# A change to a kernel

A Trainium2 kernel in raw Bass. Each change is traced through the code before it is run; then its result is given, and at the end why.

## The inputs

The reference program's inputs, by name, type and shape:

~~~text
x: float32 [8, 128, 256]
ctx_2048: float32 [8, 128, 256]
mask_BxSxS2_ff0: float32 [8, 128, 128]
mask_BxS2_bk0: bool [8, 128]
g_xattn: float32 [4]
g_ffn: float32 [4]
L0_xattn_ssm_kernel: float32 [16, 256]
L0_xattn_D: float32 [16]
L0_ffn_router_w: float32 [32, 256]
L0_ffn_e_bias: float32 [32]
L0_ffn_W_gate: float32 [32, 256, 128]
L0_ffn_W_up: float32 [32, 256, 128]
L0_ffn_W_down: float32 [32, 128, 256]
L0_ffn_shared_gate: float32 [256, 256]
L0_ffn_shared_up: float32 [256, 256]
L0_ffn_shared_down: float32 [256, 256]
L1_xattn_Wq: float32 [256, 256]
L1_xattn_bq: float32 [256]
L1_xattn_Wkv: float32 [256, 512]
L1_xattn_bkv: float32 [512]
L1_xattn_Wp: float32 [256, 256]
L1_xattn_bp: float32 [256]
L1_ffn_router_w: float32 [16, 256]
L1_ffn_router_bias: float32 [16]
L1_ffn_Wu: float32 [16, 256, 128]
L1_ffn_Wg: float32 [16, 256, 128]
L1_ffn_Wd: float32 [16, 128, 256]
L1_ffn_Su: float32 [1, 256, 256]
L1_ffn_Sg: float32 [1, 256, 256]
L1_ffn_Sd: float32 [1, 256, 256]
L2_xattn_Wq: float32 [256, 256]
L2_xattn_bq: float32 [256]
L2_xattn_Wk: float32 [256, 256]
L2_xattn_bk: float32 [256]
L2_xattn_Wv: float32 [256, 256]
L2_xattn_bv: float32 [256]
L2_ffn_gate_w: float32 [1024, 256]
L2_ffn_gate_b: float32 [1024]
L2_ffn_val_w: float32 [1024, 256]
L2_ffn_val_b: float32 [1024]
L2_ffn_out_w: float32 [256, 1024]
L2_ffn_out_b: float32 [256]
L3_ffn_Wg: float32 [256, 8]
L3_ffn_w1: float32 [8, 256, 1024]
L3_ffn_w2: float32 [8, 1024, 256]
~~~

## The kernel

This version passes the check below. Parts that the changes do not touch are left out, as marked.

~~~python
from contextlib import ExitStack
import concourse.bass as bass
from concourse import mybir
P = 128
NT = 8
T = P * NT
D = 256
DC = D // P
LN_EPS = 1e-5
MAGIC = 12582912.0
F32 = mybir.dt.float32
BF16 = mybir.dt.bfloat16
F16 = mybir.dt.float16
# ... lines 14 to 17 left out
AX = mybir.AxisListType
ARENA = 25 * 1024
WRING = 10 * 1024
class Chain:
    def __init__(self, eng, sem):
        self.eng, self.sem, self.n = eng, sem, 0
# ... lines 24 to 26 left out
    def wait(self):
        self.eng.wait_ge(self.sem, self.n)
    def step(self, ins):
        self.mark(ins)
        self.wait()
def build(nc, A, out):
    ctx = ExitStack()
    sems = {}
    def sem(name):
        if name not in sems:
            sems[name] = ctx.enter_context(nc.semaphore(name))
        return sems[name]
    def sb(name, shape, dt=F32):
        return ctx.enter_context(nc.sbuf_tensor(name, shape, dt))
    with ctx:
        psum = ctx.enter_context(nc.psum_tensor("psum", [P, 8 * 512], F32))
        bank = [psum[:, i * 512:(i + 1) * 512] for i in range(8)]
# ... lines 44 to 50 left out
        minus_base = sb("minus_base", [P, P], F16)
        identh = sb("identh", [P, P], F16)
# ... lines 53 to 64 left out
        class Region:
# ... lines 66 to 84 left out
            def f16(self, *shape):
                v = self.bf16(*shape)
                return v.bitcast(F16)
# ... lines 88 to 133 left out
        def evacuate_T(act, dst, blocks, ready, k):
            for half in range(2):
                for c in range(DC):
                    act.wait_ge(blocks, 4 * k + 2 * half + c + 1)
                    nc.scalar.copy(dst[:, c, half * 512:(half + 1) * 512], bank[2 * half + c][:]).then_inc(ready, 1)
# ... lines 139 to 170 left out
        def l0x_scalar(act):
# ... lines 172 to 176 left out
            def copy_cTr():
                for half in range(2):
                    for c in range(DC):
                        act.wait_ge(sem("cTr_blocks"), 2 * half + c + 1)
                        nc.scalar.copy(cTr[:, c, half * 512:(half + 1) * 512], bank[4 + 2 * half + c]).then_inc(sem("cTr_ready"), 1)
# ... lines 182 to 236 left out
        def l0x_vector(dve, seq):
            ln_vector(dve, seq, 0)
            dve.wait_ge(sem("xnT_ready"), 4)
            for h in range(H0):
# ... lines 241 to 250 left out
                nc.vector.tensor_reduce(
                    z.rearrange("p c (b s) -> p (c b) s", b=NT)[:, :, h * HD0:(h + 1) * HD0],
                    prod[:, s].rearrange("p c (b j i) -> p (c b) j i", b=NT, j=HD0),
                    AX.X, ALU.add).then_inc(sem("z_ready"), 1)
# ... lines 255 to 268 left out
        class Moe:
# ... lines 270 to 300 left out
            def sem(self, what):
                return sem(f"moe_{what}")
            def wait(self, eng, what, n):
                eng.wait_ge(self.sem(what), n + self.before.get(what, 0))
# ... lines 305 to 328 left out
            def slots_vector(self, dve, seq, ps):
# ... lines 330 to 349 left out
                seq.step(nc.vector.tensor_reduce(self.kweight, self.match, AX.X, ALU.add))
# ... lines 351 to 378 left out
            def rows_scalar(self, act):
                n = 0
                for g0 in range(0, self.blocks, 4):
                    for c in range(DC):
                        self.wait(act, "rowsT_blocks", n + 1)
                        w = min(4, self.blocks - g0) * P
                        nc.scalar.copy(self.rowsT[:, c, g0 * P:g0 * P + w], bank[2 + n % 2][:, 0:w]).then_inc(self.sem("rowsT_ready"), 1)
# ... lines 386 to 416 left out
        class Dense:
# ... lines 418 to 421 left out
            def sem(self, what):
                return sem(f"dense_{what}")
            def wait(self, eng, what, n):
                per_chunk = 4 if what in ("down_done", "x_added") else 2
                eng.wait_ge(self.sem(what), n + per_chunk * self.earlier)
# ... lines 427 to 509 left out
        before = sb("before", [P, P], BF16)
# ... lines 511 to 616 left out
        def l0f_scalar(act):
# ... lines 618 to 623 left out
            with act.Fori(0, E0 // RING0) as it:
                for s in range(RING0 + 2):
# ... lines 626 to 631 left out
                    if s >= 2:
                        act.wait_ge(sem("block_down_done"), e - 1)
                        nc.scalar.copy(y0[0:C0, bass.ds(e - 2, 1), :].rearrange("p o d -> p (o d)"), bank[2 + s % 2][0:C0, 0:D])\
# ... lines 635 to 638 left out
        def l0f_vector(dve, seq):
# ... lines 640 to 660 left out
            seq.step(nc.vector.tensor_scalar(mval[:, :, 0:E0], mval[:, :, 0:E0], 0.0, None, ALU.add))
            top_mask(seq, mval, mtop, mrep, E0, K0, moe0.sel)
            nc.vector.tensor_copy(moe0.selb, moe0.sel).then_inc(moe0.sem("sel_ready"), 1)
            seq.step(nc.vector.tensor_tensor(moe0.weight, moe0.sel, scores0, ALU.mult))
            seq.step(nc.vector.tensor_reduce(wsum, moe0.weight, AX.X, ALU.add))
            seq.step(nc.vector.tensor_scalar(wsum, wsum, 1e-20, None, ALU.add))
            seq.step(nc.vector.reciprocal(wsum, wsum))
            seq.step(nc.vector.scalar_tensor_tensor(moe0.weight, moe0.weight, 2.5, bcast(wsum, 2, E0), ALU.mult, ALU.mult))
            moe0.slots_vector(dve, seq, bank[5])
            shared0.vector(dve, seq)
            l1x_values_vector(dve, seq)
            seq.step(nc.vector.memset(exp_h, 0.0))
            moe0.wait(dve, "rowsT_ready", (moe0.blocks + 3) // 4 * DC)
            with dve.Fori(0, E0 // RING0) as it:
                def slots(s):
                    nc.vector.tensor_copy(exp_x[:, s % 4], moe0.rowsT[:, :, bass.ds((it * RING0 + s) * C0, C0)]).then_inc(sem("exp_x_ready"), 1)
                slots(0)
                slots(1)
                for s in range(RING0 + 1):
                    e = it * RING0 + s
                    if s + 2 < RING0:
                        slots(s + 2)
                    if s < RING0:
                        dve.wait_ge(sem("block_silu_done"), e + 1)
                        if s >= 2:
                            dve.wait_ge(sem("block_h_turned"), e - 1)
                        nc.vector.tensor_tensor(exp_h[0:C0, s % 2, :], exp_s[0:C0, s % 2, :], bank[s % 2][0:C0, P:2 * P], ALU.mult)\
                          .then_inc(sem("block_h_ready"), 1)
                    if s:
                        dve.wait_ge(sem("block_h_turned"), e)
                        if s >= 3:
                            dve.wait_ge(sem("block_down_done"), e - 2)
                        nc.vector.tensor_copy(exp_hT[:, (s - 1) % 2, :], bank[4 + (s - 1) % 2][:, 0:C0]).then_inc(sem("block_hT_ready"), 1)
            combine0_vector(dve, seq)
        def top_mask(seq, val, top8, rep, n, k, mask):
            for t in range(NT):
                seq.mark(nc.vector.max(top8[:, t, :], val[:, t, 0:n]))
            seq.wait()
            seq.step(nc.vector.memset(top8[:, :, k:8], NONE))
            for t in range(NT):
                seq.mark(nc.vector.match_replace(rep[:, t, :], top8[:, t, :], val[:, t, :], TAKEN))
            seq.wait()
            seq.step(nc.vector.tensor_scalar(mask, rep[:, :, 0:n], TAKEN, None, ALU.is_equal))
        NB3 = 31
        block_no = sb("block_no", [1, NB3])
        H2, HD2 = 16, 16
        ROWS = 64
        LN255 = 5.541263545158426
        wq2 = sb("wq2", [P, DC, D])
        wkv2 = sb("wkv2", [P, DC, 2 * D])
        wp2 = sb("wp2", [P, DC, D])
        bqk2 = sb("bqk2", [P, 2, D])
        bv2 = sb("bv2", [P, DC])
        sv2 = sb("sv2", [P, DC])
        isv2 = sb("isv2", [P, DC])
        r = Region(arena, ARENA)
        kT2 = r.bf16(H2 // 2, T)
        v2 = r.f16(NT * D).rearrange("p (t d) -> p t d", t=NT)
        am2 = r.f32(NT * H2)
        s2 = r.f32(NT * H2)
        is2 = r.f32(NT * H2)
        zs2 = r.f32(H2, NT)
        rz2 = r.f32(H2, NT)
        nmax2 = r.f32(H2 * NT)
        bias2 = r.f32(H2 * NT)
        qz2_words = arena[:, r.at:r.at + H2 // 2 * T].rearrange("p (a n) -> p a n", a=2)
        qz2 = r.bf16(2, H2 // 2, T)
        rv = Region(wring, 10 * 1024)
        rv.at = RING0 * 768
        vT2 = rv.f32(DC, T)
        vi2 = rv.bf16(DC, T)
        amk2 = rv.f32(NT * H2)
        sk2 = rv.f32(NT * H2)
        isk2 = rv.f32(NT * H2)
        rv = Region(wring, RING0 * 768)
        kf2 = rv.f32(NT, D)
        ka2 = rv.bf16(NT, H2, ROWS)
        overlay = r.at
        qf2 = r.f32(NT, D)
        qa2 = r.bf16(NT, H2, ROWS)
# ... lines 741 to 747 stand in the diff
        rT2 = [r.f16(T) for _ in range(RSLOTS2)]
        o2 = xn[:]
        oT2 = Region(arena, ARENA).f32(DC, T)
        def bf(i):
            return bank[i].bitcast(BF16)
        def turned_by_tensor(n):
            return n % 4 == 3
        def tensor_turns(n):
            return sum(turned_by_tensor(m) for m in range(n))
        def scores_at(n):
            a = 2 * (n % SRING2)
            return psum[:, a * 512:a * 512 + T]
        GH2 = 512 // (NT * HD2)
        def l1x_sync(sp):
            sp.wait_ge(sem("small_consts"), 4)
            for dst, src in ((wq2[:], A["l1_wq"].rearrange("(c p) n -> p c n", p=P)),
                             (wkv2[:], A["l1_wkv"].rearrange("(c p) n -> p c n", p=P)),
                             (wp2[:], A["l1_wp"].rearrange("(c p) n -> p c n", p=P)),
                             (bqk2[:, 0, :], A["l1_bq"].rearrange("(o n) -> o n", o=1).to_broadcast([P, D])),
                             (bqk2[:, 1, :], A["l1_bkv"][0:D].rearrange("(o n) -> o n", o=1).to_broadcast([P, D])),
                             (bv2[:], A["l1_bv"]),
                             (bp2[0:1, :], A["l1_bp"].rearrange("(o n) -> o n", o=1))):
                sp.dma_start(dst, src).then_inc(sem("l1x_loaded"), 16)
        L1X_LOADS = 16 * 7
        def l1x_gpsimd(pool):
            nc.gpsimd.memset(minus_base[:], -HALF_BASE).then_inc(sem("small_consts"), 1)
            nc.gpsimd.memset(identh[:], 0.0).then_inc(sem("small_consts"), 1)
            pool.wait_ge(sem("small_consts"), 8)
            nc.gpsimd.affine_select(out=identh[:], in_=identh[:], compare_op=ALU.not_equal, fill=1.0, base=0,
                                    pattern=[[-1, P]], channel_multiplier=1).then_inc(sem("small_consts"), 1)
            nc.gpsimd.iota(block_no[:], pattern=[[1, NB3]], base=0, channel_multiplier=0,
                           allow_small_or_imprecise_dtypes=True).then_inc(sem("small_consts"), 1)
            moe0.wait(pool, "added", NT * K0)
            nc.gpsimd.memset(qa2.rearrange("p t h r -> p (t h) r")[:, :, 3 * HD2:ROWS], 0.0).then_inc(sem("pads2_ready"), 1)
            pool.wait_ge(sem("pads2_ready"), 1)
            nc.gpsimd.memset(qz2_words[ROWS:P, 0], 0.0).then_inc(sem("pads2_ready"), 1)
# ... lines 784 to 790 stand in the diff
                if n >= RSLOTS2:
                    if turned_by_tensor(n - RSLOTS2):
                        pool.wait_ge(sem("rT2_blocks"), tensor_turns(n - RSLOTS2 + 1))
# ... lines 794 to 802 stand in the diff
        def l1x_turn_sync(sp, n):
            sp.wait_ge(sem("r2_ready"), n + 1)
            if n >= RSLOTS2:
                sp.wait_ge(sem("values2_done"), n - RSLOTS2 + 1)
            sp.dma_start_transpose(rT2[n % RSLOTS2].rearrange("p (j q) -> p j q", j=NT), r2[n % RSLOTS2])\
              .then_inc(sem(f"rT2_ready{n % RSLOTS2}"), 16)
        def pair_copied(eng, n):
            eng.wait_ge(sem("qkT2_ready"), n + 1)
            if n >= H2 // 2:
                eng.wait_ge(sem("qT2_ready"), n + 1 - H2 // 2)
        def l1x_values_tensor(pe):
            pe.wait_ge(sem("l1x_loaded"), L1X_LOADS)
            for f in range(DC):
                for half in range(2):
                    for c in range(DC):
                        last = nc.tensor.matmul(bank[2 * f + half], wkv2[:, c, D + f * P:D + (f + 1) * P],
                                                cT[:, c, half * 512:(half + 1) * 512], start=(c == 0), stop=(c == DC - 1))
                    last.then_inc(sem("v2_done"), 1)
            pe.wait_ge(sem("vf2_ready"), 4)
        def l1x_tensor(pe):
            def project(first, src, w):
                for t in range(NT):
                    for c in range(DC):
                        last = nc.tensor.matmul(bank[first + t // 2][:, t % 2 * D:(t % 2 + 1) * D], src[:, c, t * P:(t + 1) * P],
                                                w[:, c, :], start=(c == 0), stop=(c == DC - 1))
                    if t % 2:
                        last.then_inc(sem("qk2_done"), 1)
            def turn_pairs(src, numbers):
                for n in numbers:
                    if n >= 4:
                        pair_copied(pe, n - 4)
                    for t in range(NT):
                        last = nc.tensor.transpose(bf(4 + n % 4)[:, t * P:(t + 1) * P],
                                                   src[:, t, 2 * (n % 8):2 * (n % 8) + 2, :].rearrange("p a b -> p (a b)"), identb[:])
                    last.then_inc(sem("qkT2_blocks"), 1)
            project(4, cT, wkv2[:, :, 0:D])
            pe.wait_ge(sem("ka2_ready"), 1)
            turn_pairs(ka2, range(4))
            ln_tensor(pe, 2)
            pe.wait_ge(sem("xnT_ready"), 12)
            project(0, xnT, wq2[:])
            turn_pairs(ka2, range(4, H2 // 2))
            pe.wait_ge(sem("qkf2_ready"), 8)
            for t in range(NT):
                for c in range(DC):
                    last = nc.tensor.transpose(bf(t // 4)[:, (t % 4 * DC + c) * P:(t % 4 * DC + c + 1) * P],
                                               vi2[:, c, t * P:(t + 1) * P], identb[:])
                if t % 4 == 3:
                    last.then_inc(sem("v2_blocks"), 1)
            pe.wait_ge(sem("pads2_ready"), 1)
            pe.wait_ge(sem("qa2_ready"), 2)
            turn_pairs(qa2, range(H2 // 2, H2))
            pe.wait_ge(sem("v2_ready"), 2)
            pe.wait_ge(sem("pads2_ready"), 3)
            pair_copied(pe, H2 - 1)
            def scores(n):
                h, t = n // NT, n % NT
                if n >= SRING2:
                    pe.wait_ge(sem("e2_ready"), n - SRING2 + 1)
                for half in range(2):
                    last = nc.tensor.matmul(bank[2 * (n % SRING2) + half], qz2[:, h % 2, h // 2, t * P:(t + 1) * P],
                                            kT2[:, h // 2, half * 512:(half + 1) * 512], start=True, stop=True)
                last.then_inc(sem("scores2_done"), 1)
# ... lines 866 to 872 stand in the diff
            def values(n):
                h, t = n // NT, n % NT
                g = h // GH2
                turned2(pe, n)
                if t == 0 and h % GH2 == 0 and g:
                    pe.wait_ge(sem("o2_ready"), g)
                dst = bank[6][:, (h % GH2 * NT + t) * HD2:(h % GH2 * NT + t + 1) * HD2]
                for j in range(NT):
                    of_block = v2[:, j, h * HD2:(h + 1) * HD2]
                    nc.tensor.matmul(dst, rT2[n % RSLOTS2][:, j * P:(j + 1) * P], of_block, start=(j == 0), stop=False)
                    last = nc.tensor.matmul(dst, minus_base[:], of_block, start=False, stop=(j == NT - 1))
                last.then_inc(sem("values2_done"), 1)
            U = H2 * NT
            pe.wait_ge(sem("small_consts"), 9)
            for n in range(U + LAG2):
                if n < U:
                    scores(n)
                if TURN_LAG2 <= n < U + TURN_LAG2 and turned_by_tensor(n - TURN_LAG2):
                    turn(n - TURN_LAG2)
                if n >= LAG2:
                    values(n - LAG2)
            pe.wait_ge(sem("o2_ready"), H2 // GH2)
            pe.wait_ge(sem("small_consts"), 6)
            transpose_T(pe, o2, sem("oT2_blocks"))
            pe.wait_ge(sem("oT2_ready"), 4)
            for t in range(NT):
                ps = bank[4 + t // 2][:, t % 2 * D:(t % 2 + 1) * D]
                nc.tensor.matmul(ps, first_row[:], bp2[:], start=True, stop=False)
                for c in range(DC):
                    last = nc.tensor.matmul(ps, oT2[:, c, t * P:(t + 1) * P], wp2[:, c, :], start=False, stop=(c == DC - 1))
                if t % 2:
                    last.then_inc(sem("proj2_done"), 1)
        def l1x_values_scalar(act):
            act.wait_ge(sem("l1x_loaded"), L1X_LOADS)
            for f in range(DC):
                for half in range(2):
                    act.wait_ge(sem("v2_done"), 2 * f + half + 1)
                    nc.scalar.activation(vT2[:, f, half * 512:(half + 1) * 512], bank[2 * f + half], ACT.Identity,
                                         bias=bv2[:, f:f + 1]).then_inc(sem("vf2_ready"), 1)
        def l1x_scalar(act):
            kd = kf2.rearrange("p t (h d) -> p (t h) d", h=H2)
            ka = ka2.rearrange("p t h r -> p (t h) r")
            for i in range(2):
                act.wait_ge(sem("kd2_ready"), i + 1)
                nc.scalar.copy(ka[:, :, i * HD2:(i + 1) * HD2], kd).then_inc(sem("ka2_high"), 1)
            def copy_pairs(numbers):
                for n in numbers:
                    act.wait_ge(sem("qkT2_blocks"), n + 1)
                    if n < H2 // 2:
                        nc.scalar.copy(kT2[:, n, :], bf(4 + n % 4)).then_inc(sem("qkT2_ready"), 1)
                    else:
                        nc.scalar.copy(qz2[0:ROWS, 0, n % 8, :], bf(4 + n % 4)[0:ROWS]).then_inc(sem("qkT2_ready"), 1)
            ln_scalar(act, 2, lambda: copy_pairs(range(4)))
            copy_pairs(range(4, H2 // 2))
            for b in range(2):
                act.wait_ge(sem("v2_blocks"), b + 1)
                nc.scalar.copy(v2[:, 4 * b:4 * b + 4, :].rearrange("p t d -> p (t d)"), bf(b)).then_inc(sem("v2_ready"), 1)
            copy_pairs(range(H2 // 2, H2))
            def exp(n):
                h, t = n // NT, n % NT
                act.wait_ge(sem("bias2_ready"), n + 1)
                if n >= ESLOTS2:
# ... lines 935 to 951 stand in the diff
                    nc.scalar.activation(oT2[:, c, half * 512:(half + 1) * 512], bank[2 * half + c], ACT.Copy,
                                         scale=sv2[:, c:c + 1]).then_inc(sem("oT2_ready"), 1)
        def l1x_values_vector(dve, seq):
            dve.wait_ge(sem("vf2_ready"), 4)
            seq.step(nc.vector.tensor_reduce(sv2[:], vT2, AX.X, ALU.max, apply_absolute_value=True))
            seq.step(nc.vector.tensor_scalar(sv2[:], sv2[:], 1.0 / 127.0, 1e-8, ALU.mult, ALU.max))
            seq.step(nc.vector.reciprocal(isv2[:], sv2[:]))
            for c in range(DC):
                seq.mark(nc.vector.tensor_scalar(vT2[:, c, :], vT2[:, c, :], isv2[:, c:c + 1], MAGIC, ALU.mult, ALU.add))
            seq.wait()
            nc.vector.tensor_scalar(vi2, vT2, MAGIC, None, ALU.subtract).then_inc(sem("vi2_ready"), 1)
        def take2(dve, seq, j, dst, first, n, banks=4):
            for b in range(banks):
                dve.wait_ge(sem("qk2_done"), n + b + 1)
                seq.mark(nc.vector.tensor_tensor(dst[:, 2 * b:2 * b + 2, :], bank[first + b].rearrange("p (a d) -> p a d", a=2),
                                                 bcast(bqk2[:, j, :], 1, 2), ALU.add))
            seq.wait()
            nc.vector.engine_nop().then_inc(sem("qkf2_ready"), banks)
        def steps2(seq, src, am, s, inv, scale):
            seq.step(nc.vector.tensor_reduce(am, src.rearrange("p t (h d) -> p (t h) d", h=H2), AX.X, ALU.max, apply_absolute_value=True))
            seq.step(nc.vector.tensor_scalar(s, am, scale / 127.0, 1e-8, ALU.mult, ALU.max))
            seq.step(nc.vector.reciprocal(inv, s))
            if scale != 1.0:
                seq.step(nc.vector.tensor_scalar(inv, inv, scale, None, ALU.mult))
        def times2(src, by):
            v3 = src.rearrange("p t (h d) -> p (t h) d", h=H2)
            return nc.vector.tensor_tensor(v3, v3, bcast(by, 2, HD2), ALU.mult)
        def round2(src):
            flat = src.rearrange("p t d -> p (t d)")
            return nc.vector.tensor_scalar(flat, flat, MAGIC, MAGIC, ALU.add, ALU.subtract)
        def combine0_vector(dve, seq):
            k3 = kf2.rearrange("p t (h d) -> p (t h) d", h=H2)
            ka = ka2.rearrange("p t h r -> p (t h) r")
            def part(i):
                dve.wait_ge(sem("ka2_high"), i + 1)
                dve.wait_ge(sem("kd2_ready"), i + 1)
                return nc.vector.tensor_tensor(k3 if i == 0 else ka[:, :, 2 * HD2:3 * HD2], k3,
                                               ka[:, :, i * HD2:(i + 1) * HD2], ALU.subtract)
            meanwhile = (
                (2, lambda: seq.mark(nc.vector.memset(ka[:, :, 3 * HD2:ROWS], 0.0))),
                (4, lambda: take2(dve, seq, 1, kf2, 4, 0)),
                (8, lambda: steps2(seq, kf2, amk2, sk2, isk2, 1.0)),
                (13, lambda: seq.step(times2(kf2, isk2))),
                (16, lambda: seq.step(round2(kf2))),
                (19, lambda: times2(kf2, sk2).then_inc(sem("kd2_ready"), 1)),
                (24, lambda: part(0).then_inc(sem("kd2_ready"), 1)),
                (29, lambda: part(1).then_inc(sem("ka2_ready"), 1)))
            done = 0
            for n, step in meanwhile:
                moe0.combine_vector(dve, done, n, seq)
                step()
                done = n
            moe0.combine_vector(dve, done, seq=seq)
        def l1x_vector(dve, seq):
            ln_vector(dve, seq, 2)
            for half in range(2):
                four, some = slice(4 * half, 4 * half + 4), slice(4 * half * H2, (4 * half + 4) * H2)
                qf = qf2[:, four, :]
                take2(dve, seq, 0, qf, 2 * half, 4 + 2 * half, 2)
                steps2(seq, qf, am2[:, some], s2[:, some], is2[:, some], HD2 ** -0.5)
                seq.step(times2(qf, is2[:, some]))
                seq.step(round2(qf))
                nc.vector.tensor_copy(qa2[:, four, :, 0:3 * HD2].rearrange("p t h (a d) -> p (t h) a d", a=3),
                                      bcast(qf.rearrange("p t (h d) -> p (t h) d", h=H2), 2, 3)).then_inc(sem("qa2_ready"), 1)
            for n in range(H2):
                if n >= H2 // 2:
# ... lines 1018 to 1028 stand in the diff
                dve.wait_ge(sem("values2_done"), GH2 * NT * (g + 1))
                nc.vector.tensor_tensor(
                    o2.rearrange("p t (h d) -> p h t d", d=HD2)[:, g * GH2:(g + 1) * GH2],
                    bank[6].rearrange("p (h t d) -> p h t d", h=GH2, t=NT),
                    bcast(rz2[:, g * GH2:(g + 1) * GH2, :], 3, HD2), ALU.mult).then_inc(sem("o2_ready"), 1)
            pair_copied(dve, H2 - 1)
            dve.wait_ge(sem("vi2_ready"), 1)
            U = H2 * NT
            for n in range(U):
                past = n - LAG2 - 1
                if past > 0 and past % (GH2 * NT) == 0:
                    scale_out(past // (GH2 * NT) - 1)
                top(n)
            scale_out(H2 // GH2 - 1)
            for b in range(4):
                if b:
                    seq.wait()
                    tile_stats(seq, (2 * b - 2, 2 * b - 1))
                dve.wait_ge(sem("proj2_done"), b + 1)
                seq.mark(nc.vector.scalar_tensor_tensor(x[:, 2 * b:2 * b + 2, :].rearrange("p a d -> p (a d)"), bank[4 + b],
                                                        tg[:, 1:2], x[:, 2 * b:2 * b + 2, :].rearrange("p a d -> p (a d)"),
                                                        ALU.mult, ALU.add))
            seq.wait()
            tile_stats(seq, (NT - 2, NT - 1))
        def small_softmax_vector(dve, seq, n, E, ps, shifted, probs, mx, total):
            dve.wait_ge(sem("router_logits"), n)
            lg = ps[:, 0:NT * E].rearrange("p (t e) -> p t e", t=NT)
            seq.step(nc.vector.tensor_reduce(mx, lg, AX.X, ALU.max))
            nc.vector.tensor_tensor(shifted, lg, bcast(mx, 2, E), ALU.subtract).then_inc(sem("router_shifted"), 1)
            dve.wait_ge(sem("router_exp"), n)
            seq.step(nc.vector.tensor_reduce(total, probs, AX.X, ALU.add))
            seq.step(nc.vector.reciprocal(total, total))
            seq.step(nc.vector.tensor_tensor(probs, probs, bcast(total, 2, E), ALU.mult))
        def small_softmax_scalar(act, n, shifted, probs):
            act.wait_ge(sem("router_shifted"), n)
            nc.scalar.activation(probs, shifted, ACT.Exp).then_inc(sem("router_exp"), 1)
        def router_tensor(pe, E, w, ps):
            for t in range(NT):
                for c in range(DC):
                    last = nc.tensor.matmul(ps[:, t * E:(t + 1) * E], xnT[:, c, t * P:(t + 1) * P], w[:, c, :],
                                            start=(c == 0), stop=(c == DC - 1))
            last.then_inc(sem("router_logits"), 1)
        E3, K3, WN3 = 16, 2, 768
        rw3 = sb("rw3", [P, DC, E3])
        rbias3 = sb("rbias3", [P, E3])
        W3_AT = ARENA + 13 * WN3 - E3 * WN3
        w3 = both[:, W3_AT:W3_AT + E3 * WN3]
        r = Region(arena, W3_AT)
        rows3 = r.f32(NB3, D)
        at = r.at
        y3 = r.f32(NB3, D)
        hid3 = arena[:, at:at + 2 * T].rearrange("p (m n) -> p m n", m=2)
        scr3 = arena[:, at + 2 * T:at + 2 * T + 1024].rearrange("p (m n) -> p m n", m=2)
        probs3 = r.f32(NT, E3)
        shifted3 = r.f32(NT, E3)
        mx3 = r.f32(NT)
        total3 = r.f32(NT)
        val3 = r.f32(NT, E3 + 8)
        top3 = r.f32(NT, 8)
        rep3 = r.f32(NT, E3 + 8)
        sel3 = r.f32(NT, E3)
        selb3 = r.bf16(NT, E3)
        weight3 = r.f32(NT, E3)
        code3 = r.f32(NT, E3)
        code3_8 = r.f32(NT, 8)
        kcode3 = r.f32(NT, K3)
        match3 = r.f32(NT, K3, E3)
        kweight3 = r.f32(NT, K3)
        scan3 = r.f32(2, 8 + E3)
        base3 = r.f32(E3)
        ended3 = r.f32(NB3, E3)
        owner3 = r.f32(NB3)
        sh3 = r.f32(2, WN3)
        xT3 = r.f32(4, DC, P)
        s3 = r.f32(2, P)
        h3 = r.f32(2, P)
        hT3 = r.f32(2, P)
        idx3 = sb("idx3", [P, NT, K3], I32)
        w3_offset = sb("w3_offset", [1, NB3], I32)
        def shared3_loaded(pe, m):
            pe.wait_ge(sem("shared3_loaded"), 32)
        shared3 = Dense("shared3", 2, 5, lambda m: sh3[:, m, :], shared3_loaded, hid3, scr3, earlier=2)
        class Grouped:
# ... lines 1112 to 1116 left out
            def sem(self, what):
                return sem(f"moe_{what}")
            def wait(self, eng, what, n):
                eng.wait_ge(self.sem(what), n + self.before.get(what, 0))
# ... lines 1121 to 1125 left out
        def block_wait(eng, what, n):
            eng.wait_ge(sem(f"block_{what}"), E0 + n)
# ... lines 1128 to 1131 left out
        def l1f_sync2(sp):
# ... lines 1133 to 1135 left out
            for n in range(H2 * NT):
                if not turned_by_tensor(n):
# ... lines 1138 to 1143 left out
            sp.wait_ge(sem("values2_done"), H2 * NT)
# ... lines 1145 to 1215 left out
        def l1f_scalar(act):
# ... lines 1217 to 1219 left out
            def copy_rows(b):
# ... lines 1221 to 1223 left out
                nc.scalar.copy(xT3[:, b % 4].rearrange("p c t -> p (c t)"), bank[2 + b % 2][:, 0:DC * P]).then_inc(moe3.sem("rowsT_ready"), 1)
# ... lines 1225 to 1235 left out
        def l1f_vector(dve, seq):
# ... lines 1237 to 1246 left out
            seq.step(nc.vector.tensor_reduce(total3, weight3, AX.X, ALU.add))
# ... lines 1248 to 1268 left out
            seq.step(nc.vector.tensor_reduce(owner3[0:1], ended3[0:1], AX.X, ALU.add))
# ... lines 1270 to 1272 left out
            seq.step(nc.vector.tensor_reduce(kweight3, match3, AX.X, ALU.add))
# ... lines 1274 to 1346 left out
        class Attention:
            def __init__(self, name, gate, q, k, v, earlier):
                self.name, self.gate, self.q, self.k, self.v, self.earlier = name, gate, q, k, v, earlier
            def sem(self, what):
                return sem(f"attn_{what}")
            def wait(self, eng, what, n):
                per_run = NT if what in ("p_ready", "out_done") else 2
                eng.wait_ge(self.sem(what), n + per_run * self.earlier)
# ... lines 1355 to 1370 left out
            def scalar(self, act):
# ... lines 1372 to 1375 left out
                for i in range(2):
                    self.wait(act, "p_blocks", i + 1)
                    nc.scalar.copy(pT4[:, 4 * i:4 * i + 4, :].rearrange("p b q -> p (b q)"), bank[6 + i]).then_inc(self.sem("pT_ready"), 1)
            def vector(self, dve, seq, mask, offset=None, valid=None):
                for i in range(2):
# ... lines 1381 to 1386 left out
                    nc.vector.tensor_reduce(nmax4[:, four], s4[:, four, :], AX.X, ALU.max, negate=True).then_inc(self.sem("nmax_ready"), 1)
# ... lines 1388 to 1438 left out
        def l2x_scalar(act):
# ... lines 1440 to 1447 left out
            for b in range(4):
                act.wait_ge(sem("v4_done"), b + 1)
                nc.scalar.copy(v4[:, 2 * b:2 * b + 2, :].rearrange("p t d -> p (t d)"), bank[b]).then_inc(sem("v4_ready"), 1)
# ... lines 1451 to 1589 left out
        def l2f_scalar(act):
            ln_scalar(act, 5)
            for n in range(2):
                act.wait_ge(sem("xqT5_blocks"), n + 1)
                nc.scalar.copy(xqT5[:, :, n * 512:(n + 1) * 512], bf(n).rearrange("p (c t) -> p c t", c=DC)).then_inc(sem("xqT5_ready"), 1)
            act.wait_ge(sem("xqT5_blocks"), 3)
            nc.scalar.copy(invT5[0:2 * ROWS5, :], bf(2)[0:2 * ROWS5, :]).then_inc(sem("xqT5_ready"), 1)
            for t in range(NT + 2):
# ... lines 1598 to 1602 left out
                if t >= 2:
# ... lines 1604 to 1606 left out
                    nc.scalar.copy(hqT5[:, t % 2, :], bf(4 + t % 2)).then_inc(sem("hqT5_ready"), 1)
# ... lines 1608 to 1616 left out
        def l2f_vector(dve, seq):
# ... lines 1618 to 1620 left out
            for half in range(2):
                four = slice(4 * half, 4 * half + 4)
                seq.step(nc.vector.tensor_reduce(gx5[:, four], xn[:, four, :], AX.X, ALU.max, apply_absolute_value=True))
# ... lines 1624 to 1638 left out
            def hidden(t):
# ... lines 1640 to 1647 left out
                seq.step(nc.vector.tensor_reduce(gh5[:, i:i + 1], h5[:, i, :], AX.X, ALU.max, apply_absolute_value=True))
# ... lines 1649 to 1685 left out
        def l3x_vector(dve, seq):
            ln_vector(dve, seq, 6)
            dve.wait_ge(sem("mask6_steps"), 2)
            seq.step(nc.vector.tensor_reduce(valid6, mask6, AX.X, ALU.max))
# ... lines 1690 to 1904 left out
~~~

## The check

Each version is built for the chip and then run in the instruction-level simulator with its race detector on. The run must end, and the outputs must be finite and agree with the reference within bounds. A version can fail by a data race, a semaphore race, a deadlock, NaN or inf, wrong values, a read of memory that it has not written, or a refusal by the build. The simulator fills memory that was never written with NaN and refuses most reads of bytes that still belong to an earlier tile.

## Change 1, to the kernel above

~~~diff
--- before.py
+++ after.py
@@ -741,7 +741,7 @@
         r = Region(arena, ARENA)
         r.at = overlay
         SRING2, ESLOTS2, RSLOTS2 = 3, 3, 5
-        LAG2, TURN_LAG2, COPY_LAG2 = 6, 4, 3
+        LAG2, TURN_LAG2, COPY_LAG2 = 6, 4, 4
         HALF_BASE = 1024.0
         e2 = r.f32(ESLOTS2, T)
         r2 = [r.f16(T) for _ in range(RSLOTS2)]
@@ -784,7 +784,13 @@
             nc.gpsimd.memset(qz2_words[0:ROWS, 1], 0.0).then_inc(sem("pads2_ready"), 1)
             pool.wait_ge(sem("pads2_ready"), 3)
         def l1x_rounds_gpsimd(pool):
-            for n in range(H2 * NT):
+            U = H2 * NT
+            def copy_T(n):
+                pool.wait_ge(sem("rT2_blocks"), tensor_turns(n + 1))
+                if n >= RSLOTS2:
+                    pool.wait_ge(sem("values2_done"), n - RSLOTS2 + 1)
+                nc.gpsimd.tensor_copy(rT2[n % RSLOTS2], bank[7].bitcast(F16)).then_inc(sem("rT2_by_pool"), 1)
+            def round_block(n):
                 pool.wait_ge(sem("e2_ready"), n + 1)
                 if n:
                     pool.wait_ge(sem("r2_ready"), n)
@@ -794,9 +800,22 @@
                     else:
                         turned2(pool, n - RSLOTS2)
                 nc.gpsimd.tensor_scalar(r2[n % RSLOTS2], e2[:, n % ESLOTS2, :], 1.0, HALF_BASE, ALU.mult, ALU.add).then_inc(sem("r2_ready"), 1)
+            def exp_bias(n):
+                h, t = n // NT, n % NT
+                pool.wait_ge(sem("nmax2_ready"), n + 1)
+                nc.gpsimd.tensor_scalar(bias2[:, n:n + 1], nmax2[:, n:n + 1], s2[:, t * H2 + h:t * H2 + h + 1], LN255,
+                                        ALU.mult, ALU.add).then_inc(sem("bias2_ready"), 1)
+            exp_bias(0)
+            for n in range(U + COPY_LAG2):
+                if n + 1 < U:
+                    exp_bias(n + 1)
+                if n < U:
+                    round_block(n)
+                if n >= COPY_LAG2 and turned_by_tensor(n - COPY_LAG2):
+                    copy_T(n - COPY_LAG2)
         def turned2(eng, n):
             if turned_by_tensor(n):
-                eng.wait_ge(sem("rT2_by_scalar"), tensor_turns(n + 1))
+                eng.wait_ge(sem("rT2_by_pool"), tensor_turns(n + 1))
             else:
                 by_dma = sum(not turned_by_tensor(m) for m in range(n % RSLOTS2, n + 1, RSLOTS2))
                 eng.wait_ge(sem(f"rT2_ready{n % RSLOTS2}"), 16 * by_dma)
@@ -866,7 +885,7 @@
             def turn(n):
                 pe.wait_ge(sem("r2_ready"), n + 1)
                 if tensor_turns(n):
-                    pe.wait_ge(sem("rT2_by_scalar"), tensor_turns(n))
+                    pe.wait_ge(sem("rT2_by_pool"), tensor_turns(n))
                 for j in range(NT):
                     last = nc.tensor.transpose(bank[7].bitcast(F16)[:, j * P:(j + 1) * P], r2[n % RSLOTS2][:, j * P:(j + 1) * P], identh[:])
                 last.then_inc(sem("rT2_blocks"), 1)
@@ -935,17 +954,8 @@
                     act.wait_ge(sem("r2_ready"), n - ESLOTS2 + 1)
                 nc.scalar.activation(e2[:, n % ESLOTS2, :], scores_at(n), ACT.Exp, bias=bias2[:, n:n + 1],
                                      scale=s2[:, t * H2 + h:t * H2 + h + 1], accum_out=zs2[:, h, t:t + 1]).then_inc(sem("e2_ready"), 1)
-            def copy_T(n):
-                act.wait_ge(sem("rT2_blocks"), tensor_turns(n + 1))
-                if n >= RSLOTS2:
-                    act.wait_ge(sem("values2_done"), n - RSLOTS2 + 1)
-                nc.scalar.copy(rT2[n % RSLOTS2], bank[7].bitcast(F16)).then_inc(sem("rT2_by_scalar"), 1)
-            U = H2 * NT
-            for n in range(U + COPY_LAG2):
-                if n < U:
-                    exp(n)
-                if n >= COPY_LAG2 and turned_by_tensor(n - COPY_LAG2):
-                    copy_T(n - COPY_LAG2)
+            for n in range(H2 * NT):
+                exp(n)
             for half in range(2):
                 for c in range(DC):
                     act.wait_ge(sem("oT2_blocks"), 2 * half + c + 1)
@@ -1018,11 +1028,8 @@
                     dve.wait_ge(sem("qkT2_blocks"), n + 1)
                     nc.vector.tensor_copy(qz2[ROWS:P, 1, n % 8, :], bf(4 + n % 4)[ROWS:P]).then_inc(sem("qT2_ready"), 1)
             def top(n):
-                h, t = n // NT, n % NT
                 dve.wait_ge(sem("scores2_done"), n + 1)
-                seq.step(nc.vector.tensor_reduce(nmax2[:, n:n + 1], scores_at(n), AX.X, ALU.max, negate=True))
-                nc.vector.tensor_scalar(bias2[:, n:n + 1], nmax2[:, n:n + 1], s2[:, t * H2 + h:t * H2 + h + 1], LN255,
-                                        ALU.mult, ALU.add).then_inc(sem("bias2_ready"), 1)
+                nc.vector.tensor_reduce(nmax2[:, n:n + 1], scores_at(n), AX.X, ALU.max, negate=True).then_inc(sem("nmax2_ready"), 1)
             def scale_out(g):
                 dve.wait_ge(sem("e2_ready"), GH2 * NT * (g + 1))
                 seq.step(nc.vector.reciprocal(rz2[:, g * GH2:(g + 1) * GH2, :], zs2[:, g * GH2:(g + 1) * GH2, :]))
~~~

### Trace

1. The diff, hunk by hunk.
- Constants: `COPY_LAG2` goes from 3 to 4.
- `l1x_rounds_gpsimd`: the single loop becomes three helpers. `copy_T` reads `bank[7].bitcast(F16)` and writes `rT2[n % RSLOTS2]` with `nc.gpsimd.tensor_copy`, incrementing `rT2_by_pool`. `round_block` is the old body. `exp_bias` reads `nmax2[:, n:n+1]` and `s2`, writes `bias2[:, n:n+1]`, waits on `nmax2_ready` and increments `bias2_ready`.
- `turned2` and PE `turn`: the wait moves from `rT2_by_scalar` to `rT2_by_pool`.
- `l1x_scalar`: `copy_T` is removed and the loop runs only `exp(n)` for 128 units.
- `top(n)` on the Vector engine: the `seq.step` on the reduce and the bias `tensor_scalar` go; the reduce now increments `nmax2_ready`.

2. Names and counts. `nmax2_ready` is incremented once per `top(n)`, in order, and Pool waits for n + 1. `bias2_ready` is incremented once per `exp_bias(n)`, and ScalarE waits for n + 1 in `exp`. `rT2_by_scalar` has no printed incrementer left and no printed waiter left. `rT2_by_pool` is incremented once per turned unit, n = 3, 7, 11, ..., 127, so 32 times. `tensor_turns(4)` = 1 and `tensor_turns(128)` = 32, so the counts agree.

3. Does the new Pool order stall? At n = 0: `exp_bias(0)`, `exp_bias(1)`, `round_block(0)`. `exp_bias(1)` needs `nmax2_ready` >= 2, so `top(1)`, so `scores2_done` >= 2. PE issues scores(0), scores(1) and scores(2) without an `e2_ready` wait, because `SRING2` is 3. That closes. `round_block(0)` then needs `e2_ready` >= 1, which follows `bias2_ready` >= 1, already given.
At n = 2, `exp_bias(3)` needs scores(3), which needs `e2_ready` >= 1. exp(0) does not depend on Pool beyond `bias2_ready` 1. At n = 3, `exp_bias(4)` needs scores(4) and so `e2_ready` >= 2; exp(1) needs bias 2. exp(3) needs `r2_ready` >= 1, given at n = 0. No stall.

4. First turned unit, n = 3. PE issues turn(3) at its n = 7, after scores(7). scores(7) needs `e2_ready` >= 5, so exp(4), which needs bias 5 and `r2_ready` >= 2. Pool gives bias 5 at its n = 3. turn(3) itself needs `r2_ready` >= 4. Pool's `copy_T(3)` comes at Pool n = 7, after `exp_bias(8)` and `round_block(7)`. `exp_bias(8)` needs top(8), hence scores(8), which PE issues at its n = 8. Before scores(8) PE runs turn(3) and values(1) at n = 7. values(1) needs `turned2(1)`, a DMA of r2(1). scores(8) needs `e2_ready` >= 6, that is exp(5), which needs `r2_ready` >= 3. All of this is behind Pool n = 7. No cycle.

5. A middle question: does `round_block(8)` wait on something behind `copy_T`? `n - RSLOTS2` is 3, turned, so it waits `rT2_blocks` >= 1, from turn(3). Closed. `copy_T(7)` at Pool n = 11 waits `rT2_blocks` >= 2, turn(7) at PE n = 11, and `values2_done` >= 3, values(2) at PE n = 8. turn(7) waits `rT2_by_pool` >= 1, from Pool n = 7. `exp_bias(12)` at Pool n = 11 needs scores(12) at PE n = 12, behind values(5) at PE n = 11; values(5) needs the DMA of r2(5), given at Pool n = 5. values(3) at PE n = 9 needs `rT2_by_pool` >= 1 from `copy_T(3)`, at Pool n = 7, whose predecessor `exp_bias(8)` needs only PE n = 8. That margin is exact but holds.

6. Does `scale_out` close a cycle? `scale_out(g)` runs on the Vector engine before top(n) when n - 7 is a multiple of `GH2 * NT`. `GH2` = 512 // 128 = 4, so the multiple is 32, and the first is n = 39. It waits `values2_done` >= 32, values(31), at PE n = 37. values(31) is turned: it needs `tensor_turns(32)` = 8 on `rT2_by_pool`, from `copy_T(31)` at Pool n = 35. Pool n = 35 needs `exp_bias(36)`, so top(36), before top(39). Closed. PE values(32) at n = 38 waits `o2_ready` >= 1; scores(38) precedes it at PE n = 38, and `scale_out(0)` needs nothing later. Pool n = 38 needs top(39), which follows `scale_out(0)`. Closed.

7. The tail. Pool n = 131 does `copy_T(127)`, which needs turn(127) at PE n = 131. values(127) comes at PE n = 133. Counts reach 32. Closed.

8. Ordering of the removed same-engine step. `seq.step` held the bias op until the reduce had completed; now `nmax2_ready` rises on the reduce itself, so Pool reads the value after it lands. `s2` is written by the Vector engine in `steps2` through `seq.step`, before top(0), so the same wait covers it. `zs2`/`e2` reuse in `scale_out` keeps its waits. PSUM reuse of score banks: scores(n) waits `e2_ready` n - 2, exp after bias after nmax, so the reduce is covered transitively.

9. Operand legality of `exp_bias`: `bias2`, `nmax2` and `s2` are `Region` views on `arena`, which is SBUF by its use in DMA and matmul operands. Pool may read and write them. Closed.

10. Operand legality of `copy_T`: the source is `bank[7].bitcast(F16)`. `bank` is a list of slices of `psum`, made by `nc.psum_tensor("psum", [P, 8 * 512], F32)`, so bank 7 is PSUM columns 3584 to 4095. The engine is `nc.gpsimd`. The Trainium skill's PSUM page states that GpSimd has no PSUM read or write port and that an instruction there with a PSUM operand fails the back end's verifier. Could the code direct it elsewhere? The call names `nc.gpsimd.tensor_copy` outright, and no printed line stages the turned block in bank 7 into SBUF ahead of it. The instruction is emitted for n = 3 on every build, whatever the schedule.

11. Weighing. Semaphore counts, the Pool order and slot reuse all hold. The GpSimd read of bank 7 is illegal and is met when the kernel is built, before any run. The forecast is a refusal by the build, with certainty on any schedule.

Verdict before the run: the build refuses it (chance of passing: 2 in 100).

### Result

The version was refused by the build.

~~~text
ValueError: I-991 (InstTensorCopy): ins[0], tensor 'psum', is in PSUM, which the Pool engine (nc.gpsimd) cannot read or write, and the compiler refuses it. Issue this instruction on nc.vector or nc.scalar, or give it a tensor in SBUF
  line 1822, in build: @block.gpsimd
  line 1828, in _: l1x_rounds_gpsimd(pool)
  line 815, in l1x_rounds_gpsimd: copy_T(n - COPY_LAG2)
  line 792, in copy_T: nc.gpsimd.tensor_copy(rT2[n % RSLOTS2], bank[7].bitcast(F16)).then_inc(sem("rT2_by_pool"), 1)
~~~

## Trying a fix

Step 10 found it: `ins[0]` of the refused copy is `bank[7].bitcast(F16)`, a slice of `psum`, issued by Pool's `copy_T` (lines 815 and 792). The copy needs an engine that reads PSUM. ScalarE held it before, so `copy_T` and its semaphore name return there; `exp_bias` stays on Pool.

~~~diff
--- before.py
+++ after.py
@@ -786,9 +786,4 @@
         def l1x_rounds_gpsimd(pool):
             U = H2 * NT
-            def copy_T(n):
-                pool.wait_ge(sem("rT2_blocks"), tensor_turns(n + 1))
-                if n >= RSLOTS2:
-                    pool.wait_ge(sem("values2_done"), n - RSLOTS2 + 1)
-                nc.gpsimd.tensor_copy(rT2[n % RSLOTS2], bank[7].bitcast(F16)).then_inc(sem("rT2_by_pool"), 1)
             def round_block(n):
                 pool.wait_ge(sem("e2_ready"), n + 1)
@@ -804,17 +799,16 @@
                 h, t = n // NT, n % NT
                 pool.wait_ge(sem("nmax2_ready"), n + 1)
+                if n:
+                    pool.wait_ge(sem("bias2_ready"), n)
                 nc.gpsimd.tensor_scalar(bias2[:, n:n + 1], nmax2[:, n:n + 1], s2[:, t * H2 + h:t * H2 + h + 1], LN255,
                                         ALU.mult, ALU.add).then_inc(sem("bias2_ready"), 1)
             exp_bias(0)
-            for n in range(U + COPY_LAG2):
+            for n in range(U):
                 if n + 1 < U:
                     exp_bias(n + 1)
-                if n < U:
-                    round_block(n)
-                if n >= COPY_LAG2 and turned_by_tensor(n - COPY_LAG2):
-                    copy_T(n - COPY_LAG2)
+                round_block(n)
         def turned2(eng, n):
             if turned_by_tensor(n):
-                eng.wait_ge(sem("rT2_by_pool"), tensor_turns(n + 1))
+                eng.wait_ge(sem("rT2_by_scalar"), tensor_turns(n + 1))
             else:
                 by_dma = sum(not turned_by_tensor(m) for m in range(n % RSLOTS2, n + 1, RSLOTS2))
@@ -886,5 +880,5 @@
                 pe.wait_ge(sem("r2_ready"), n + 1)
                 if tensor_turns(n):
-                    pe.wait_ge(sem("rT2_by_pool"), tensor_turns(n))
+                    pe.wait_ge(sem("rT2_by_scalar"), tensor_turns(n))
                 for j in range(NT):
                     last = nc.tensor.transpose(bank[7].bitcast(F16)[:, j * P:(j + 1) * P], r2[n % RSLOTS2][:, j * P:(j + 1) * P], identh[:])
@@ -955,6 +949,15 @@
                 nc.scalar.activation(e2[:, n % ESLOTS2, :], scores_at(n), ACT.Exp, bias=bias2[:, n:n + 1],
                                      scale=s2[:, t * H2 + h:t * H2 + h + 1], accum_out=zs2[:, h, t:t + 1]).then_inc(sem("e2_ready"), 1)
-            for n in range(H2 * NT):
-                exp(n)
+            def copy_T(n):
+                act.wait_ge(sem("rT2_blocks"), tensor_turns(n + 1))
+                if n >= RSLOTS2:
+                    act.wait_ge(sem("values2_done"), n - RSLOTS2 + 1)
+                nc.scalar.copy(rT2[n % RSLOTS2], bank[7].bitcast(F16)).then_inc(sem("rT2_by_scalar"), 1)
+            U = H2 * NT
+            for n in range(U + COPY_LAG2):
+                if n < U:
+                    exp(n)
+                if n >= COPY_LAG2 and turned_by_tensor(n - COPY_LAG2):
+                    copy_T(n - COPY_LAG2)
             for half in range(2):
                 for c in range(DC):
~~~

Pool then names only SBUF operands. With `COPY_LAG2` at 4, `copy_T(3)` follows `exp(7)` and waits for `turn(3)`, which needs nothing later; `values(3)` comes two PE steps afterwards. Successive `exp_bias` calls had no completion wait between them. The added wait orders them as `round_block` orders `r2_ready`. The remaining risk is a race on the new `nmax2_ready` or in left-out lines. Chance of passing: 86 in 100.

The patched version passed the check.

The run confirms that `copy_T` on ScalarE and `exp_bias` on Pool pass together; the patched version was not run on a chip. The patch cures the fault and gives up the Pool copy, leaving `COPY_LAG2` at 4. It also adds more order than the fault needed: `exp_bias(n)` now waits for `exp_bias(n - 1)`, an overlap lost. No message showed a race there, and no run tested that wait alone. VectorE could also read bank 7.

## Why change 1 failed

The deciding rule is that GpSimd can neither read nor write PSUM. The message states it, and so does the Trainium skill's page on PSUM. A `bitcast` changes only the dtype, not the memory, and semaphore counts and loop order play no part. Before the change the copy was `nc.scalar.copy`, on an engine that can read PSUM, and Pool's own `tensor_scalar` in that loop named only `r2` and `e2`.

On a chip. The build refuses this version, so no program exists and nothing reaches a chip.

The trace in hindsight. Step 10 decided it: it followed `bank[7]` back to `nc.psum_tensor` and set that against the engine in `nc.gpsimd.tensor_copy`.

One statement in step 5 is false: "That margin is exact". `copy_T(3)` is issued at Pool n = 7. The first score blocked behind values(3) at PE n = 9 is scores(10), which Pool first needs for `exp_bias(10)` at n = 9. `copy_T(3)` could therefore be issued one Pool trip later, at n = 8, and still close no cycle. The conclusion of no cycle is unaffected.

The patched version settles that `exp_bias` on Pool, there with its wait on `bias2_ready`, and the single increment on `nmax2_ready` pass the check. The failing version's order with `copy_T` on Pool was not run. Step 9 inferred that `arena` is in SBUF, since its allocation is left out.

To carry over. When work is moved from ScalarE or VectorE to GpSimd, trace every operand of each moved instruction back to its allocation before counting semaphores. An operand that comes from `psum_tensor`, through slices or a `bitcast`, cannot be used there.
